# A change to a kernel

A Trainium2 kernel in raw Bass. Each change is traced through the code before it is run; then its result is given, and at the end why.

## The inputs

From the reference program:

~~~python
kernel_name = 'mk_vit_tower_postln_d1_tok_img256_r4_991035'
~~~

The reference program's inputs, by name, type and shape:

~~~text
x: float32 [16, 3, 128, 128]
L0_tok_conv_w: float32 [64, 3, 16, 16]
L0_tok_conv_b: float32 [64]
L0_tok_ln_w: float32 [64]
L0_tok_ln_b: float32 [64]
L0_tok_qkv_w: float32 [192, 64]
L0_tok_qkv_b: float32 [192]
L0_tok_proj_w: float32 [64, 64]
L0_tok_proj_b: float32 [64]
L0_tok_ff_w1: float32 [256, 64]
L0_tok_ff_b1: float32 [256]
L0_tok_ff_w2: float32 [64, 256]
L0_tok_ff_b2: float32 [64]
L0_attn_Wq: float32 [64, 64]
L0_attn_bq: float32 [64]
L0_attn_Wk: float32 [64, 64]
L0_attn_bk: float32 [64]
L0_attn_Wv: float32 [64, 64]
L0_attn_bv: float32 [64]
L0_attn_beta: float32 [2]
L0_ffn_ln1_w: float32 [64]
L0_ffn_ln2_w: float32 [64]
L0_ffn_wq: float32 [64, 64]
L0_ffn_wk: float32 [32, 64]
L0_ffn_wv: float32 [32, 64]
L0_ffn_wo: float32 [64, 64]
L0_ffn_router_w: float32 [8, 64]
L0_ffn_w1: float32 [8, 170, 64]
L0_ffn_w2: float32 [8, 64, 170]
L0_ffn_w3: float32 [8, 170, 64]
~~~

## The kernel

This version passes the check below. Parts that the changes do not touch are left out, as marked.

~~~python
from contextlib import ExitStack
import concourse.bass as bass
from concourse import mybir
ALU = mybir.AluOpType
ACT = mybir.ActivationFunctionType
AX = mybir.AxisListType.X
F32 = mybir.dt.float32
F32R = mybir.dt.float32r
BF16 = mybir.dt.bfloat16
P = 128
B, C, IMG, PATCH = 16, 3, 128, 16
GRID = IMG // PATCH
N = GRID * GRID
D = 64
HALF = 64
COLS = B * N * D // P
HC = COLS // 2
KCH = C * PATCH * PATCH // P
W8 = B // 2
HEADS, HD = 8, 8
FF = 256
FH, FHD, FKV = 4, 16, 2
NE, HID = 8, 170
REST = HID - P
PER = P // REST
RESTS = [list(range(e, min(e + PER, NE))) for e in range(0, NE, PER)]
CH = NE + len(RESTS)
DOWN = NE * D + NE * D
EPS = 1e-5
EPS_RMS = 1e-6
PACK_A = dict(ident=P, conv=KCH * D, conv_b=D, pos=N, ln_w=1, ln_b=1)
PACK_B = dict(ff1=FF, ff1_b=2, ff2=2 * D, ff2_b=1, wq=P, wk=P, wv=P, proj=P, bq=1, bk=1, bv=1, bp=1,
              head_mask=HEADS)
PACK_C = dict(aq=P, ak=P, av=P, abq=1, abk=1, abv=D, beta=2, cosines=2 * N,
              fq=P, fq_turned=P, fk=P, fk_turned=P, fv=2 * FKV * FHD, fo=P, router=NE, rope_cos=N, rope_sin=N,
              causal=FH * N, fhead_mask=FH, rank=NE, ln1=1, ln2=1)
PACK_D = dict(up=2 * CH * P)
PACK_E = dict(down=DOWN)
def width(pack):
    return sum(pack.values())
def columns(pack, name):
    at = 0
    for key, n in pack.items():
        if key == name:
            return slice(at, at + n)
        at += n
    raise KeyError(name)
def build(nc, x, pack_a, pack_b, pack_c, pack_d, pack_e, out):
    with ExitStack() as ctx:
        def sb(name, shape, dt=F32):
            return ctx.enter_context(nc.sbuf_tensor(name, shape, dt))
        made = {}
        def sem(name):
            if name not in made:
                made[name] = ctx.enter_context(nc.semaphore(name))
            return made[name]
        PS = ctx.enter_context(nc.psum_tensor("PS", [P, 8, 512], F32))
        A = sb("pack_a_sb", [P, width(PACK_A)])
        Bp = sb("pack_b_sb", [P, width(PACK_B)])
        Cp = sb("pack_c_sb", [P, width(PACK_C)])
        up_w = sb("up_w", [P, 2 * CH * P])
        up_hi = sb("up_hi", [P, 2 * CH * P], F32R)
        up_lo = sb("up_lo", [P, 2 * CH * P], F32R)
        down_w = sb("down_w", [P, DOWN])
        def a(name):
            return A[:, columns(PACK_A, name)]
        def b(name):
            return Bp[:, columns(PACK_B, name)]
        def c(name):
            return Cp[:, columns(PACK_C, name)]
        shared_x = sb("shared_x", [P, KCH * 1024])
        shared_p = sb("shared_p", [P, 4 * COLS])
        shared_f = sb("shared_f", [P, 4 * COLS])
        VO1 = 2 * W8 * 4 * P
        shared_h = sb("shared_h", [P, max(VO1 + W8 * HEADS * N, CH * 2 * COLS)])
        x_sb = shared_x[:, :].rearrange("q (k c) -> q k c", k=KCH)
        patches = shared_p[:, :].rearrange("q (k c) -> q k c", k=2)
        x_patches = shared_f[:, :].rearrange("q (k c) -> q k c", k=2)
# ... lines 79 to 93 left out
        h2 = sb("h2", [P, COLS])
        h3 = sb("h3", [P, COLS])
        q_diag = sb("q_diag", [P, W8, 2, N])
        kf = sb("kf", [P, COLS])
        vo = shared_h[:, 0:VO1].rearrange("q (p t c d) -> q p t c d", p=2, t=W8, c=4)
        k_heads = shared_h[:, VO1:VO1 + W8 * HEADS * N].rearrange("q (w h n) -> q w h n", w=W8, h=HEADS)
        top = sb("top", [P, 2, HEADS])
        shifted = sb("shifted", [P, 2, COLS])
        probs = sb("probs", [P, 2, COLS])
        recip = sb("recip", [HALF, 2, COLS])
        attended = sb("attended", [P, COLS])
        bias = sb("bias", [P, N])
        q2_diag = sb("q2_diag", [P, W8, 2, N])
        k2 = sb("k2", [P, COLS])
        v2 = sb("v2", [P, W8, D + 1])
        s2 = sb("s2", [P, COLS])
        s2_top = sb("s2_top", [P, W8])
        s2_shift = sb("s2_shift", [P, COLS])
        p2 = sb("p2", [P, 4, P])
        r2 = sb("r2", [P, W8])
# ... lines 114 to 118 left out
        rope = shared_f[:, :].rearrange("q (k c) -> q k c", k=4)
        kr = sb("kr", [P, COLS])
        q3_diag = sb("q3_diag", [P, W8, 2, N])
        VO3 = 2 * W8 * FKV * P
        vo3 = shared_x[:, 0:VO3].rearrange("q (p t c d) -> q p t c d", p=2, t=W8, c=FKV)
        k3_heads = shared_x[:, VO3:VO3 + W8 * FH * N].rearrange("q (w h n) -> q w h n", w=W8, h=FH)
        causal_bf = sb("causal_bf", [P, FH * N], BF16)
        ident_bf = sb("ident_bf", [P, P], BF16)
        attended3 = attended
# ... lines 128 to 131 left out
        xf = sb("xf", [P, 2, COLS], F32R)
        router_s = sb("router_s", [P, NE])
        router_hi = sb("router_hi", [P, NE], F32R)
        router_lo = sb("router_lo", [P, NE], F32R)
        gate = shared_p[:, 0:2 * COLS].rearrange("q (k c) -> q k c", k=2)
        hh = shared_h[:, 0:CH * 2 * COLS].rearrange("q (c s t) -> q c s t", c=CH, s=2)
        small = {k: sb("r_" + k, [P, 8, NE]) for k in
                 ("shift", "exp", "prob", "same1", "rank1", "one1", "prob2", "same2", "rank2", "one2",
# ... lines 140 to 142 left out
        weighted = shared_p[:, 2 * COLS:].rearrange("q (k e d) -> q k e d", k=2, e=NE)
# ... lines 144 to 146 left out
        def tiles(t):
            return t[:, :].rearrange("q (t d) -> q t d", d=D)
        def half(t, g):
            return t[:, g * HC:(g + 1) * HC]
        def diagonal(t, h2, p, g, chunks, step, wide, ones):
            row = t.shape[1]
            per = chunks * P
            return bass.AP(t, (HALF * h2) * row + p * W8 * per + g * 4 * per + h2 * wide + ones * D,
                           [[row, HALF], [per, 4], [step, chunks], [1, wide]])
        def vo_part(h2, p, g, ones=0):
            return diagonal(shared_h, h2, p, g, 4, P + 2 * HD, HD, ones)
        def vo3_part(h2, p, g, ones=0):
            return diagonal(shared_x, h2, p, g, FKV, P + 2 * FHD, FHD, ones)
        block = ctx.enter_context(nc.Block())
        @block.sync
        def _(sp):
            def load_x(k):
                ch, ph = k // 2, k % 2
                rows = x[:, ch].rearrange("b (i r) w -> b i (r w)", i=GRID)[:, :, ph * 1024:(ph + 1) * 1024]
                sp.dma_start(x_sb[:, k, :], rows).then_inc(sem(f"x_loaded{k}"), 16)
            sp.dma_start(A[:, :], pack_a).then_inc(sem("pack_a_loaded"), 16)
            for k in range(KCH):
                load_x(k)
            sp.dma_start(Bp[:, :], pack_b).then_inc(sem("pack_b_loaded"), 16)
            sp.dma_start(up_w[:, :], pack_d).then_inc(sem("up_w_loaded"), 16)
            sp.dma_start(Cp[:, :], pack_c).then_inc(sem("pack_c_loaded"), 16)
            sp.dma_start(down_w[:, :], pack_e).then_inc(sem("down_w_loaded"), 16)
            for s in range(2):
                sp.wait_ge(sem("out_normed"), s + 1)
                dst = out.rearrange("(s u p) n d -> s u (p n) d", s=2, p=2)[s].rearrange("u q d -> q u d")
                sp.dma_start(dst, out_sb[:, s]).then_inc(sem("stored"), 16)
            sp.wait_ge(sem("stored"), 32)
        @block.tensor
        def _(pe):
# ... lines 181 to 198 left out
                m.then_inc(sem("conv_summed"), 1)
            def ffn(name, src, u_banks):
                for g in range(2):
                    pe.wait_ge(sem(name + "_in"), g + 1)
                    for m in range(2):
                        for s in range(2):
                            r = slice(HALF * s, HALF * s + HALF)
                            t = mm(PS[:, u_banks[g] + s, m * HC:(m + 1) * HC], b("ff1")[r, m * P:(m + 1) * P],
                                   src[r, g * HC:(g + 1) * HC], start=True, stop=True)
                    t.then_inc(sem(name + "_up"), 1)
                for g in range(2):
                    pe.wait_ge(sem(name + "_gelu"), 2 * g + 2)
                    for s in range(2):
                        r = slice(HALF * s, HALF * s + HALF)
                        for m in range(2):
                            t = mm(PS[r, 6 + g, 0:HC], b("ff2")[:, m * D:(m + 1) * D],
                                   hidden[:, m, s, g * HC:(g + 1) * HC], start=(m == 0), stop=(m == 1))
                    t.then_inc(sem(name + "_down"), 1)
            def values(src, w, wide, bank, g):
                for u in (2 * g, 2 * g + 1):
                    at = (u % 2) * 2 * wide
                    t = mm(PS[:, bank, at:at + 2 * wide], src[:, u * P:(u + 1) * P], w, start=True, stop=True)
                return t
# ... lines 222 to 244 left out
            def scores1(w):
                if w % 4 == 0:
                    pe.wait_ge(sem("q1_act"), w // 4 + 1)
                    pe.wait_ge(sem("q1_dve"), w // 4 + 1)
                    pe.wait_ge(sem("k1_act"), w // 4 + 1)
                    pe.wait_ge(sem("k1_dve"), w // 4 + 1)
                if w >= 2:
                    pe.wait_ge(sem("att1_shifted"), w - 1)
                mm(PS[:, 6 + w % 2, :], q_diag[:, w].rearrange("q s n -> q (s n)"),
                   k_heads[:, w].rearrange("q h n -> q (h n)"), start=True, stop=True).then_inc(sem("att1_scores"), 1)
            def turn1(w):
                pe.wait_ge(sem("att1_shifted"), w + 1)
                if w >= 2:
                    pe.wait_ge(sem("att1_probs"), w - 1)
                for ch in range(4):
                    t = tp(PS[:, w % 2, ch * P:(ch + 1) * P], shifted[:, w % 2, ch * P:(ch + 1) * P], ident)
                t.then_inc(sem("att1_turned"), 1)
            def mix1(w):
                if w % 4 == 0:
                    pe.wait_ge(sem("v1_act"), w // 4 + 1)
                    pe.wait_ge(sem("v1_dve"), w // 4 + 1)
                pe.wait_ge(sem("att1_probs"), w + 1)
                for s in range(2):
                    at = ((w % 4) * 2 + s) * D
                    for ch in range(4):
                        t = mm(PS[:, 4 + w // 4, at:at + D], vo[:, w % 2, (w // 2) * 2 + s, ch],
                               probs[:, w % 2, ch * P + s * HALF:ch * P + (s + 1) * HALF],
                               start=(ch == 0), stop=(ch == 3))
                t.then_inc(sem("att1_mixed"), 1)
            pe.wait_ge(sem("vo_made"), 1)
            for w in range(W8 + 2):
# ... lines 276 to 278 left out
                    turn1(w - 1)
                if w >= 2:
                    mix1(w - 2)
            def project1(g):
                pe.wait_ge(sem("att1_ready"), g + 1)
                mm(PS[:, 2 + g, 0:HC], b("proj"), half(attended, g),
                   start=True, stop=True).then_inc(sem("proj_mm"), 1)
            project1(0)
            project1(1)
            ffn("ffn2", h2, (0, 4))
            pe.wait_ge(sem("pack_c_loaded"), 16)
            for g in range(2):
                pe.wait_ge(sem("h3_ready"), g + 1)
                cols = slice(g * HC, (g + 1) * HC)
                mm(PS[:, 4 * g, 0:HC], c("aq"), h3[:, cols], start=True, stop=True).then_inc(sem("q2_mm"), 1)
                mm(PS[:, 4 * g + 1, 0:HC], c("ak"), h3[:, cols], start=True, stop=True).then_inc(sem("k2_mm"), 1)
                values(h3, c("av"), D, 4 * g + 2, g).then_inc(sem("v2_mm"), 1)
                for u in (2 * g, 2 * g + 1):
# ... lines 297 to 346 left out
            def turn3(i):
                pe.wait_ge(sem("att3_shifted"), i + 1)
                if i >= 2:
                    pe.wait_ge(sem("att3_probs"), i - 1)
                for n in range(4):
                    t = tp(PS[:, 2 + 4 * (i % 2), n * P:(n + 1) * P], shifted[:, i % 2, n * P:(n + 1) * P], ident)
                t.then_inc(sem("att3_turned"), 1)
            def mix3(i):
                if i % 2 == 0:
                    pe.wait_ge(sem("v3_ready"), i // 2 + 1)
                pe.wait_ge(sem("att3_probs"), i + 1)
                for w in (2 * i, 2 * i + 1):
                    for s in range(2):
                        at = ((w % 4) * 2 + s) * D
                        for ch in range(FKV):
                            n = (w % 2) * FKV + ch
                            t = mm(PS[:, 3 + 4 * (w // 4), at:at + D], vo3[:, w % 2, (w // 2) * 2 + s, ch],
                                   probs[:, i % 2, n * P + s * HALF:n * P + (s + 1) * HALF],
                                   start=(ch == 0), stop=(ch == FKV - 1))
                t.then_inc(sem("att3_mixed"), 1)
            pe.wait_ge(sem("causal_made"), 1)
            pe.wait_ge(sem("ident_bf_made"), 1)
# ... lines 369 to 372 left out
                    turn3(i)
                if i >= 1:
                    mix3(i - 1)
            for g in range(2):
                pe.wait_ge(sem("att3_ready"), g + 1)
                values(attended3, c("fo"), D, 4 * g, g).then_inc(sem("fo_mm"), 1)
            for g in range(2):
                pe.wait_ge(sem("parts_ready"), g + 1)
# ... lines 381 to 393 left out
            for s in range(2):
                for ch in range(CH):
                    n = s * CH + ch
                    if n >= 2:
                        pe.wait_ge(sem("hh_ready"), n - 1)
                    for v in range(2):
                        at = (2 * ch + v) * P
                        mm(PS[:, 3 + 3 * (n % 2) + v, :], up_hi[:, at:at + P], xf[:, s, :], start=True, stop=False)
                        t = mm(PS[:, 3 + 3 * (n % 2) + v, :], up_lo[:, at:at + P], xf[:, s, :], start=False, stop=True)
                        t.then_inc(sem("up_mm"), 1)
            pe.wait_ge(sem("down_w_loaded"), 16)
            for n in range(8):
                s, u = n // 4, n % 4
                if n % 4 == 0:
                    pe.wait_ge(sem("hh_ready"), CH * (s + 1))
                if n == 3:
                    pe.wait_ge(sem("logits_read"), 1)
                if n >= 4:
                    pe.wait_ge(sem("tile_weighted"), n - 3)
                bank = (0, 1, 5, 2)[n % 4]
                tok = slice(u * P, (u + 1) * P)
                for ex in range(NE):
                    mm(PS[:, bank, ex * D:(ex + 1) * D], hh[:, ex, s, tok], down_w[:, ex * D:(ex + 1) * D],
                       start=(ex == 0), stop=False, skip_group_check=True)
                for r, experts in enumerate(RESTS):
                    cols = slice(experts[0] * D, (experts[-1] + 1) * D)
                    t = mm(PS[:, bank, cols], hh[:, NE + r, s, tok], down_w[:, NE * D + cols.start:NE * D + cols.stop],
                           start=False, stop=True, skip_group_check=True)
                t.then_inc(sem("down_mm"), 1)
        @block.scalar
        def _(act):
            f = nc.scalar.activation
            for k in range(KCH):
                act.wait_ge(sem("patches_turned"), 2 * k + 1)
                if k >= 2:
                    act.wait_ge(sem("conv_summed"), k - 1)
                f(patches[:, k % 2, 0:512], PS[:, 2 * (k % 2), :], ACT.Copy).then_inc(sem("patches_copied_act"), 1)
            def squares_of(name, src):
                for g in range(2):
                    act.wait_ge(sem(name + "_centred"), g + 1)
                    f(half(squares, g), half(src, g), ACT.Square).then_inc(sem(name + "_squared"), 1)
            def gelus(name, u_banks):
                for g in range(2):
                    act.wait_ge(sem(name + "_up"), g + 1)
                    for m in range(2):
                        f(hidden[:, m, :, g * HC:(g + 1) * HC],
                          PS[:, u_banks[g]:u_banks[g] + 2, m * HC:(m + 1) * HC],
                          ACT.Gelu_apprx_tanh, bias=b("ff1_b")[:, m:m + 1]).then_inc(sem(name + "_gelu"), 1)
# ... lines 442 to 448 left out
            for g in range(2):
# ... lines 450 to 459 left out
                if g == 0:
                    act.wait_ge(sem("vo_made"), 1)
                act.wait_ge(sem("v1_mm"), g + 1)
                src = PS[HALF:P, 4 + g, 0:HC].rearrange("q (t c e d) -> q t c e d", t=4, c=4, e=2)
                for h2_ in range(2):
# ... lines 465 to 467 left out
            for w in range(W8):
                act.wait_ge(sem("att1_turned"), w + 1)
                if w >= 2:
                    act.wait_ge(sem("att1_mixed"), w - 1)
                f(probs[:, w % 2, :], PS[:, w % 2, :], ACT.Exp, scale=scale1).then_inc(sem("att1_probs"), 1)
            gelus("ffn2", (0, 4))
            act.wait_ge(sem("pack_c_loaded"), 16)
            for g in range(2):
                ws = slice(4 * g, 4 * g + 4)
                cols = slice(g * HC, (g + 1) * HC)
                act.wait_ge(sem("q2_mm"), g + 1)
                for s in range(2):
                    r = slice(HALF * s, HALF * s + HALF)
# ... lines 481 to 483 left out
            for g in range(2):
                act.wait_ge(sem("att2_turned"), g + 1)
                f(p2[:, 2 * g:2 * g + 2, :], PS[:, 4 * g + 1, 0:HC].rearrange("q (u n) -> q u n", n=P),
                  ACT.Exp).then_inc(sem("att2_probs"), 1)
# ... lines 488 to 493 left out
            for g in range(2):
# ... lines 495 to 502 left out
                t.then_inc(sem("v3_ready"), 1)
                act.wait_ge(sem("kr_ready"), g + 1)
                for h in range(FH):
                    t = f(k3_heads[:, 4 * g:4 * g + 4, h, :], half(kr, g).rearrange("q (w n) -> q w n", n=N),
# ... lines 507 to 509 left out
            for i in range(4):
                act.wait_ge(sem("att3_turned"), i + 1)
                if i >= 2:
                    act.wait_ge(sem("att3_mixed"), i - 1)
                f(probs[:, i % 2, :], PS[:, 2 + 4 * (i % 2), :], ACT.Exp, scale=scale3).then_inc(sem("att3_probs"), 1)
            squares_of("rms2", h5)
            act.wait_ge(sem("parts_turned"), 1)
            f(xf[:, 0, :], PS[:, 1, :], ACT.Copy).then_inc(sem("xf_ready"), 1)
            act.wait_ge(sem("logits_read"), 1)
            f(small["exp"][:, :, :], small["shift"][:, :, :], ACT.Exp).then_inc(sem("router_exp"), 1)
            for n in range(2 * CH):
                act.wait_ge(sem("up_mm"), 2 * n + 1)
                if n >= 2:
                    act.wait_ge(sem("hh_ready"), n - 1)
                f(gate[:, n % 2, :], PS[:, 3 + 3 * (n % 2), :], ACT.Silu).then_inc(sem("gated"), 1)
            for s in range(2):
                act.wait_ge(sem("lnf_centred"), s + 1)
                f(half(squares, s), half(centred, s), ACT.Square).then_inc(sem("lnf_squared"), 1)
        @block.gpsimd
        def _(pool):
            g_ = nc.gpsimd
            g_.memset(minus_half[:, :], -0.5).then_inc(sem("minus_half_made"), 1)
            g_.memset(q_diag[:, :, :, :], 0.0)
            g_.memset(q2_diag[:, :, :, :], 0.0)
            g_.memset(q3_diag[:, :, :, :], 0.0)
            g_.memset(v2[:, :, D:D + 1], 1.0).then_inc(sem("zeros_made"), 1)
            g_.memset(vo[:, :, :, :, :], 0.0).then_inc(sem("vo_zero"), 1)
            for n in range(8):
                pool.wait_ge(sem("vo_zero"), n + 1)
                g_.memset(vo_part(n // 4, n // 2 % 2, n % 2, ones=1), 1.0).then_inc(sem("vo_zero"), 1)
            pool.wait_ge(sem("vo_zero"), 9)
            g_.memset(spare[:, 0:1], 0.0).then_inc(sem("vo_made"), 1)
            def powers(name):
                for g in range(2):
                    pool.wait_ge(sem(name + "_var"), g + 1)
                    g_.tensor_tensor(rstd[:, 4 * g:4 * g + 4], var[:, 4 * g:4 * g + 4],
                                     minus_half[:, 4 * g:4 * g + 4], ALU.pow).then_inc(sem(name + "_rstd"), 1)
            pool.wait_ge(sem("minus_half_made"), 1)
            powers("ln0")
            pool.wait_ge(sem("conv_summed"), KCH)
            g_.memset(vo3[:, :, :, :, :], 0.0).then_inc(sem("vo3_zero"), 1)
            for n in range(8):
                pool.wait_ge(sem("vo3_zero"), n + 1)
                g_.memset(vo3_part(n // 4, n // 2 % 2, n % 2, ones=1), 1.0).then_inc(sem("vo3_zero"), 1)
            pool.wait_ge(sem("vo3_zero"), 9)
            g_.memset(spare[:, 0:1], 0.0).then_inc(sem("vo3_made"), 1)
            pool.wait_ge(sem("pack_c_loaded"), 16)
            g_.tensor_scalar(router_s[:, :], c("router"), c("ln2"), None, ALU.mult).then_inc(sem("router_s"), 1)
            pool.wait_ge(sem("router_s"), 1)
            g_.tensor_copy(router_hi[:, :], router_s[:, :]).then_inc(sem("router_h"), 1)
            pool.wait_ge(sem("router_h"), 1)
            g_.tensor_tensor(router_lo[:, :], router_s[:, :], router_hi[:, :].bitcast(F32),
                             ALU.subtract).then_inc(sem("router_made"), 1)
            g_.tensor_copy(causal_bf[:, :], c("causal")).then_inc(sem("causal_made"), 1)
            g_.tensor_copy(ident_bf[:, :], a("ident")).then_inc(sem("ident_bf_made"), 1)
            pool.wait_ge(sem("up_w_loaded"), 16)
            g_.tensor_scalar(up_w[:, :], up_w[:, :], c("ln2"), None, ALU.mult).then_inc(sem("up_scaled"), 1)
            pool.wait_ge(sem("up_scaled"), 1)
            g_.tensor_copy(up_hi[:, :], up_w[:, :]).then_inc(sem("up_h"), 1)
            pool.wait_ge(sem("up_h"), 1)
            g_.tensor_tensor(up_lo[:, :], up_w[:, :], up_hi[:, :].bitcast(F32), ALU.subtract).then_inc(sem("up_split"), 1)
            powers("ln1")
            powers("rms1")
            for g in range(2):
                pool.wait_ge(sem("rope_q"), g + 1)
                for s in range(2):
                    r = slice(HALF * s, HALF * s + HALF)
                    cols = slice(g * HC, (g + 1) * HC)
                    if g or s:
                        pool.wait_ge(sem("q3_ready"), 2 * g + s)
                    g_.tensor_tensor(q3_diag[r, 4 * g:4 * g + 4, s, :],
                                     rope[r, 0, cols].rearrange("q (w n) -> q w n", n=N),
                                     rope[r, 1, cols].rearrange("q (w n) -> q w n", n=N), ALU.add)\
                        .then_inc(sem("q3_ready"), 1)
            pool.wait_ge(sem("q3_ready"), 4)
            powers("rms2")
            pool.wait_ge(sem("rms2_centred"), 2)
            g_.tensor_tensor(h45[:, :], h4[:, :], h5[:, :], ALU.add).then_inc(sem("h45_ready"), 1)
            powers("lnf")
        @block.vector
        def _(ve):
# ... lines 591 to 615 left out
            def group(k):
                ve.wait_ge(sem(f"x_loaded{k}"), 16)
                if k >= 2:
                    ve.wait_ge(sem("patches_turned"), 2 * k - 2)
                v.tensor_copy(x_patches[:, k % 2, :].rearrange("q (j r w) -> q j r w", j=GRID, r=8),
                              x_sb[:, k, :].rearrange("q (r j w) -> q j r w", r=8, j=GRID)).then_inc(sem("x_grouped"), 1)
# ... lines 622 to 627 left out
                    ve.wait_ge(sem("conv_summed"), k - 1)
# ... lines 629 to 631 left out
            ve.wait_ge(sem("conv_summed"), KCH)
# ... lines 633 to 650 left out
            for g in range(2):
# ... lines 652 to 669 left out
                t.then_inc(sem("v1_dve"), 1)
            def shift(name, bank, n):
                ve.wait_ge(sem(name + "_scores"), n + 1)
                if n >= 2:
                    ve.wait_ge(sem(name + "_turned"), n - 1)
                rows = PS[:, bank, :].rearrange("q (h n) -> q h n", n=N)
                v.reduce_max(top[:, n % 2, :], rows, AX).then_inc(sem(name + "_top"), 1)
                ve.wait_ge(sem(name + "_top"), n + 1)
                v.tensor_tensor(shifted[:, n % 2, :].rearrange("q (h n) -> q h n", n=N), rows,
                                top[:, n % 2, :].unsqueeze(2).to_broadcast([P, 8, N]), ALU.subtract)\
                    .then_inc(sem(name + "_shifted"), 1)
            def divide(name, bank, g, dst):
                ve.wait_ge(sem(name + "_mixed"), (4 if name == "att1" else 2) * (g + 1))
                v.reciprocal(recip[:, g, :], PS[HALF:P, bank, :]).then_inc(sem(name + "_recip"), 1)
                ve.wait_ge(sem(name + "_recip"), g + 1)
                for s in range(2):
                    t = v.tensor_tensor(dst[HALF * s:HALF * s + HALF, g * HC:(g + 1) * HC].rearrange("q (w n) -> q w n", n=N),
                                        PS[0:HALF, bank, :].rearrange("q (w s n) -> q w s n", s=2, n=N)[:, :, s],
                                        recip[:, g, :].rearrange("q (w s n) -> q w s n", s=2, n=N)[:, :, s], ALU.mult)
                t.then_inc(sem(name + "_ready"), 1)
            for w in range(W8):
                shift("att1", 6 + w % 2, w)
                if w == 6:
                    divide("att1", 4, 0, attended)
            divide("att1", 5, 1, attended)
            ve.wait_ge(sem("proj_bias_made"), 1)
            for g in range(2):
                ve.wait_ge(sem("proj_mm"), g + 1)
                v.scalar_tensor_tensor(out=half(h2, g), in0=PS[:, 2 + g, 0:HC], scalar=proj_bias[:, 0:1],
                                       in1=half(h0, g), op0=ALU.add, op1=ALU.add).then_inc(sem("ffn2_in"), 1)
            ve.wait_ge(sem("pack_c_loaded"), 16)
            v.tensor_scalar(bias[:, :], c("cosines")[:, N:2 * N], c("beta")[:, 1:2], None, ALU.mult).then_inc(sem("bias_part"), 1)
            ve.wait_ge(sem("bias_part"), 1)
            v.scalar_tensor_tensor(out=bias[:, :], in0=c("cosines")[:, 0:N], scalar=c("beta")[:, 0:1], in1=bias[:, :],
                                   op0=ALU.mult, op1=ALU.add).then_inc(sem("bias_made"), 1)
            for g in range(2):
                ve.wait_ge(sem("ffn2_down"), g + 1)
                v.scalar_tensor_tensor(out=half(h3, g), in0=PS[:, 6 + g, 0:HC], scalar=b("ff2_b"),
                                       in1=half(h2, g), op0=ALU.add, op1=ALU.add).then_inc(sem("h3_ready"), 1)
            for g in range(2):
                cols = slice(g * HC, (g + 1) * HC)
# ... lines 711 to 753 left out
            for g in range(2):
# ... lines 755 to 764 left out
                ve.wait_ge(sem("rope_k"), g + 1)
                v.tensor_tensor(half(kr, g), rope[:, 2, cols], rope[:, 3, cols], ALU.add).then_inc(sem("kr_ready"), 1)
            for i in range(4):
                shift("att3", (0, 4, 1, 5)[i], i)
            divide("att3", 3, 0, attended3)
            divide("att3", 7, 1, attended3)
            for g in range(2):
                ve.wait_ge(sem("fo_mm"), g + 1)
                v.tensor_tensor(half(h5, g), PS[:, 4 * g, 0:HC], half(h4, g), ALU.add).then_inc(sem("rms2_centred"), 1)
            normalise("rms2", h5, lambda g: tiles(h5n)[:, 4 * g:4 * g + 4], EPS_RMS)
            for g in range(2):
# ... lines 776 to 783 left out
            ve.wait_ge(sem("parts_turned"), 1)
            v.tensor_copy(xf[:, 1, :], PS[:, 5, :]).then_inc(sem("xf_ready"), 1)
            def spread(name):
                return few[name][:, :].unsqueeze(2).to_broadcast([P, 8, NE])
# ... lines 788 to 794 left out
            def top_of(dst, src):
                return lambda: v.reduce_max(few[dst][:, :], small[src][:, :, :], AX)
            def pair(dst, x0, x1, op):
                return lambda: v.tensor_tensor(small[dst][:, :, :], small[x0][:, :, :], x1, op)
            def few_pair(dst, x0, x1, op):
                return lambda: v.tensor_tensor(few[dst][:, :], few[x0][:, :], few[x1][:, :], op)
# ... lines 801 to 824 left out
            for n in range(2 * CH):
                s, ch = n // CH, n % CH
                ve.wait_ge(sem("gated"), n + 1)
                ve.wait_ge(sem("up_mm"), 2 * n + 2)
                v.tensor_tensor(hh[:, ch, s, :], PS[:, 4 + 3 * (n % 2), :], gate[:, n % 2, :], ALU.mult)\
                    .then_inc(sem("hh_ready"), 1)
                if n < len(router_steps):
                    if n == 0:
# ... lines 833 to 835 left out
                    router_steps[n]().then_inc(routed, 1)
            ve.wait_ge(routed, len(router_steps) + 1)
            for s in range(2):
                for u in range(4):
                    n = 4 * s + u
                    ve.wait_ge(sem("down_mm"), n + 1)
                    v.tensor_tensor(weighted[:, n % 2], PS[:, (0, 1, 5, 2)[n % 4], :].rearrange("q (e d) -> q e d", d=D),
                                    small["weights"][:, 2 * u + s, :].unsqueeze(2).to_broadcast([P, NE, D]), ALU.mult)\
                        .then_inc(sem("tile_weighted"), 1)
                    ve.wait_ge(sem("tile_weighted"), n + 1)
# ... lines 846 to 865 left out
def layouts(np, t):
    def w(name):
        return np.asarray(t[name])
    def both(m):
        return np.concatenate([m, m], axis=0)
    def diag(m):
        n = m.shape[1]
        z = np.zeros((P, 2 * n), np.float32)
        z[:D, :n] = m
        z[D:, n:] = m
        return z
    def col(vec):
        return both(vec.reshape(D, 1))
    def row(vec):
        return np.broadcast_to(vec.reshape(1, -1), (P, vec.size))
    def pack(names, parts):
        assert {k: v.shape[1] for k, v in parts.items()} == names, \
            {k: v.shape for k, v in parts.items() if v.shape[1] != names.get(k)}
        return np.ascontiguousarray(np.concatenate([parts[k] for k in names], axis=1))
# ... lines 885 to 890 left out
        ident=np.eye(P, dtype=np.float32), conv=conv, conv_b=row(w("L0_tok_conv_b")), pos=both(pe.T),
# ... lines 892 to 913 left out
    pack_c = pack(PACK_C, dict(
# ... lines 915 to 920 left out
        rope_cos=both(np.tile(cos, (FH, 1))), rope_sin=both(np.tile(sign * sin, (FH, 1))),
        causal=both(np.tile(causal, (1, FH))),
        fhead_mask=(feature // FHD == np.arange(FH)[None, :]).astype(np.float32),
        rank=row(np.arange(NE, 0, -1).astype(np.float32)), ln1=col(w("L0_ffn_ln1_w")), ln2=col(w("L0_ffn_ln2_w"))))
    up = np.zeros((CH, 2, P, D), np.float32)
    down = np.zeros((P, DOWN), np.float32)
    w2 = w("L0_ffn_w2").transpose(0, 2, 1)
    for v, name in enumerate(("L0_ffn_w1", "L0_ffn_w3")):
        up[:NE, v] = w(name)[:, :P]
        for r, experts in enumerate(RESTS):
            for n, ex in enumerate(experts):
                up[NE + r, v, n * REST:(n + 1) * REST] = w(name)[ex, P:]
    for ex in range(NE):
        down[:, ex * D:(ex + 1) * D] = w2[ex, :P]
        n = ex % PER
        down[n * REST:(n + 1) * REST, (NE + ex) * D:(NE + ex + 1) * D] = w2[ex, P:]
    pack_d = np.ascontiguousarray(both(up.reshape(2 * CH * P, D).T))
    return dict(x=np.ascontiguousarray(w("x")), pack_a=pack_a, pack_b=pack_b, pack_c=pack_c, pack_d=pack_d, pack_e=down)
def kernel(**inputs):
    import numpy as np
    import concourse.bacc as bacc
    from concourse.bass_utils import run_bass_kernel_spmd
    nc = bacc.Bacc("TRN2", target_bir_lowering=False, num_devices=1)
    arrays, args = {}, []
    for name, arr in layouts(np, inputs).items():
        arrays[name + "_dram"] = arr
        args.append(nc.dram_tensor(name + "_dram", arr.shape, mybir.dt.from_np(arr.dtype), kind="ExternalInput").ap())
    args.append(nc.dram_tensor("out_dram", (B, N, D), F32, kind="ExternalOutput").ap())
    build(nc, *args)
    r = run_bass_kernel_spmd(nc, [arrays], core_ids=[0])
    return r.results[0]["out_dram"]
~~~

## The check

Each version is built for the chip and then run in the instruction-level simulator with its race detector on. The run must end, and the outputs must be finite and agree with the reference within bounds. A version can fail by a data race, a semaphore race, a deadlock, NaN or inf, wrong values, a read of memory that it has not written, or a refusal by the build. The simulator fills memory that was never written with NaN and refuses most reads of bytes that still belong to an earlier tile. The race detector takes semaphore waits and drains, with what follows from them, as order. Queue order serves between TensorE's matmuls and transposes, except in the row-tile case below; on another engine it does not order a compute instruction's write after an earlier compute instruction's read, whatever the distance. It also counts as data races, when nothing orders them, two engines on one PSUM bank and 32-partition quadrant, reads included; two matmuls from different row tiles of one tiling mode into one bank and quadrant; and two Pool instructions in which different Q7 cores both read or both write the same 16 partitions, the cores being counted from each operand's start partition. A wait on an engine's compute instruction covers its earlier compute instructions. Most reads of SBUF or PSUM bytes last written under another tensor's name are refused, padding included.

## Change 1, to the kernel above

~~~diff
--- before.py
+++ after.py
@@ -21,11 +21,11 @@
 FF = 256
 FH, FHD, FKV = 4, 16, 2
 NE, HID = 8, 170
-REST = HID - P
-PER = P // REST
-RESTS = [list(range(e, min(e + PER, NE))) for e in range(0, NE, PER)]
-CH = NE + len(RESTS)
-DOWN = NE * D + NE * D
+CH = -(-NE * HID // P)
+UPBUF = 3
+def experts_of(chunk):
+    return range(chunk * P // HID, min((chunk * P + P - 1) // HID, NE - 1) + 1)
+DOWN_AT = [D * sum(len(experts_of(ch)) for ch in range(n)) for n in range(CH + 1)]
 EPS = 1e-5
 EPS_RMS = 1e-6
 PACK_A = dict(ident=P, conv=KCH * D, conv_b=D, pos=N, ln_w=1, ln_b=1)
@@ -35,7 +35,7 @@
               fq=P, fq_turned=P, fk=P, fk_turned=P, fv=2 * FKV * FHD, fo=P, router=NE, rope_cos=N, rope_sin=N,
               causal=FH * N, fhead_mask=FH, rank=NE, ln1=1, ln2=1)
 PACK_D = dict(up=2 * CH * P)
-PACK_E = dict(down=DOWN)
+PACK_E = dict(down=DOWN_AT[CH])
 def width(pack):
     return sum(pack.values())
 def columns(pack, name):
@@ -61,7 +61,7 @@
         up_w = sb("up_w", [P, 2 * CH * P])
         up_hi = sb("up_hi", [P, 2 * CH * P], F32R)
         up_lo = sb("up_lo", [P, 2 * CH * P], F32R)
-        down_w = sb("down_w", [P, DOWN])
+        down_w = sb("down_w", [P, DOWN_AT[CH]])
         def a(name):
             return A[:, columns(PACK_A, name)]
         def b(name):
@@ -71,8 +71,7 @@
         shared_x = sb("shared_x", [P, KCH * 1024])
         shared_p = sb("shared_p", [P, 4 * COLS])
         shared_f = sb("shared_f", [P, 4 * COLS])
-        VO1 = 2 * W8 * 4 * P
-        shared_h = sb("shared_h", [P, max(VO1 + W8 * HEADS * N, CH * 2 * COLS)])
+        shared_h = sb("shared_h", [P, CH * 2 * COLS])
         x_sb = shared_x[:, :].rearrange("q (k c) -> q k c", k=KCH)
         patches = shared_p[:, :].rearrange("q (k c) -> q k c", k=2)
         x_patches = shared_f[:, :].rearrange("q (k c) -> q k c", k=2)
@@ -95,18 +94,19 @@
         h3 = sb("h3", [P, COLS])
         q_diag = sb("q_diag", [P, W8, 2, N])
         kf = sb("kf", [P, COLS])
-        vo = shared_h[:, 0:VO1].rearrange("q (p t c d) -> q p t c d", p=2, t=W8, c=4)
-        k_heads = shared_h[:, VO1:VO1 + W8 * HEADS * N].rearrange("q (w h n) -> q w h n", w=W8, h=HEADS)
+        k_heads = shared_h[:, 0:W8 * HEADS * N].rearrange("q (w h n) -> q w h n", w=W8, h=HEADS)
+        vo = sb("vo", [P, 2, W8, 4, 2, HD + 1])
+        r1 = sb("r1", [P, W8, HEADS])
         top = sb("top", [P, 2, HEADS])
         shifted = sb("shifted", [P, 2, COLS])
         probs = sb("probs", [P, 2, COLS])
-        recip = sb("recip", [HALF, 2, COLS])
         attended = sb("attended", [P, COLS])
         bias = sb("bias", [P, N])
         q2_diag = sb("q2_diag", [P, W8, 2, N])
         k2 = sb("k2", [P, COLS])
         v2 = sb("v2", [P, W8, D + 1])
         s2 = sb("s2", [P, COLS])
+        on = s2[:, :].rearrange("q (w d) -> q w d", d=D)
         s2_top = sb("s2_top", [P, W8])
         s2_shift = sb("s2_shift", [P, COLS])
         p2 = sb("p2", [P, 4, P])
@@ -119,9 +119,8 @@
         rope = shared_f[:, :].rearrange("q (k c) -> q k c", k=4)
         kr = sb("kr", [P, COLS])
         q3_diag = sb("q3_diag", [P, W8, 2, N])
-        VO3 = 2 * W8 * FKV * P
-        vo3 = shared_x[:, 0:VO3].rearrange("q (p t c d) -> q p t c d", p=2, t=W8, c=FKV)
-        k3_heads = shared_x[:, VO3:VO3 + W8 * FH * N].rearrange("q (w h n) -> q w h n", w=W8, h=FH)
+        vo3 = sb("vo3", [P, 2, W8, FKV, 2, FHD + 1])
+        k3_heads = shared_x[:, 0:W8 * FH * N].rearrange("q (w h n) -> q w h n", w=W8, h=FH)
         causal_bf = sb("causal_bf", [P, FH * N], BF16)
         ident_bf = sb("ident_bf", [P, P], BF16)
         attended3 = attended
@@ -133,7 +132,7 @@
         router_s = sb("router_s", [P, NE])
         router_hi = sb("router_hi", [P, NE], F32R)
         router_lo = sb("router_lo", [P, NE], F32R)
-        gate = shared_p[:, 0:2 * COLS].rearrange("q (k c) -> q k c", k=2)
+        gate = shared_f[:, 0:UPBUF * COLS].rearrange("q (k c) -> q k c", k=UPBUF)
         hh = shared_h[:, 0:CH * 2 * COLS].rearrange("q (c s t) -> q c s t", c=CH, s=2)
         small = {k: sb("r_" + k, [P, 8, NE]) for k in
                  ("shift", "exp", "prob", "same1", "rank1", "one1", "prob2", "same2", "rank2", "one2",
@@ -148,15 +147,12 @@
             return t[:, :].rearrange("q (t d) -> q t d", d=D)
         def half(t, g):
             return t[:, g * HC:(g + 1) * HC]
-        def diagonal(t, h2, p, g, chunks, step, wide, ones):
-            row = t.shape[1]
-            per = chunks * P
-            return bass.AP(t, (HALF * h2) * row + p * W8 * per + g * 4 * per + h2 * wide + ones * D,
-                           [[row, HALF], [per, 4], [step, chunks], [1, wide]])
-        def vo_part(h2, p, g, ones=0):
-            return diagonal(shared_h, h2, p, g, 4, P + 2 * HD, HD, ones)
-        def vo3_part(h2, p, g, ones=0):
-            return diagonal(shared_x, h2, p, g, FKV, P + 2 * FHD, FHD, ones)
+        def vo_part(h2, p, g):
+            return vo[HALF * h2:HALF * h2 + HALF, p, 4 * g:4 * g + 4, :, h2, 0:HD]
+        def vo3_part(h2, p, g):
+            return vo3[HALF * h2:HALF * h2 + HALF, p, 4 * g:4 * g + 4, :, h2, 0:FHD]
+        UP_BANKS = (3, 6, 0)
+        DOWN_BANKS = (5, 2, 3, 4)
         block = ctx.enter_context(nc.Block())
         @block.sync
         def _(sp):
@@ -264,12 +260,13 @@
                     pe.wait_ge(sem("v1_act"), w // 4 + 1)
                     pe.wait_ge(sem("v1_dve"), w // 4 + 1)
                 pe.wait_ge(sem("att1_probs"), w + 1)
+                wide = 2 * (HD + 1)
                 for s in range(2):
-                    at = ((w % 4) * 2 + s) * D
+                    r = slice(HALF * s, HALF * s + HALF)
                     for ch in range(4):
-                        t = mm(PS[:, 4 + w // 4, at:at + D], vo[:, w % 2, (w // 2) * 2 + s, ch],
-                               probs[:, w % 2, ch * P + s * HALF:ch * P + (s + 1) * HALF],
-                               start=(ch == 0), stop=(ch == 3))
+                        at = ((w % 4) * 4 + ch) * wide
+                        t = mm(PS[r, 4 + w // 4, at:at + wide], probs[:, w % 2, ch * P + s * HALF:ch * P + (s + 1) * HALF],
+                               vo[:, w % 2, (w // 2) * 2 + s, ch].rearrange("q e d -> q (e d)"), start=True, stop=True)
                 t.then_inc(sem("att1_mixed"), 1)
             pe.wait_ge(sem("vo_made"), 1)
             for w in range(W8 + 2):
@@ -279,12 +276,21 @@
                     turn1(w - 1)
                 if w >= 2:
                     mix1(w - 2)
+            def mixed_to_features(name, bank, g):
+                pe.wait_ge(sem(name + "_divided"), g + 1)
+                for w in range(4 * g, 4 * g + 4):
+                    for s in range(2):
+                        r = slice(HALF * s, HALF * s + HALF)
+                        t = mm(PS[r, bank, (w % 4) * N:(w % 4 + 1) * N], on[r, w, :], ident[r, r], start=True, stop=True)
+                t.then_inc(sem(name + "_back"), 1)
             def project1(g):
                 pe.wait_ge(sem("att1_ready"), g + 1)
                 mm(PS[:, 2 + g, 0:HC], b("proj"), half(attended, g),
                    start=True, stop=True).then_inc(sem("proj_mm"), 1)
-            project1(0)
-            project1(1)
+            for g in range(2):
+                mixed_to_features("att1", g, g)
+            for g in range(2):
+                project1(g)
             ffn("ffn2", h2, (0, 4))
             pe.wait_ge(sem("pack_c_loaded"), 16)
             for g in range(2):
@@ -355,14 +361,16 @@
                 if i % 2 == 0:
                     pe.wait_ge(sem("v3_ready"), i // 2 + 1)
                 pe.wait_ge(sem("att3_probs"), i + 1)
+                wide = 2 * (FHD + 1)
                 for w in (2 * i, 2 * i + 1):
                     for s in range(2):
-                        at = ((w % 4) * 2 + s) * D
+                        r = slice(HALF * s, HALF * s + HALF)
                         for ch in range(FKV):
                             n = (w % 2) * FKV + ch
-                            t = mm(PS[:, 3 + 4 * (w // 4), at:at + D], vo3[:, w % 2, (w // 2) * 2 + s, ch],
+                            at = ((w % 4) * FKV + ch) * wide
+                            t = mm(PS[r, 3 + 4 * (w // 4), at:at + wide],
                                    probs[:, i % 2, n * P + s * HALF:n * P + (s + 1) * HALF],
-                                   start=(ch == 0), stop=(ch == FKV - 1))
+                                   vo3[:, w % 2, (w // 2) * 2 + s, ch].rearrange("q e d -> q (e d)"), start=True, stop=True)
                 t.then_inc(sem("att3_mixed"), 1)
             pe.wait_ge(sem("causal_made"), 1)
             pe.wait_ge(sem("ident_bf_made"), 1)
@@ -373,6 +381,8 @@
                     turn3(i)
                 if i >= 1:
                     mix3(i - 1)
+            for g in range(2):
+                mixed_to_features("att3", 2 + 4 * g, g)
             for g in range(2):
                 pe.wait_ge(sem("att3_ready"), g + 1)
                 values(attended3, c("fo"), D, 4 * g, g).then_inc(sem("fo_mm"), 1)
@@ -394,31 +404,29 @@
             for s in range(2):
                 for ch in range(CH):
                     n = s * CH + ch
-                    if n >= 2:
-                        pe.wait_ge(sem("hh_ready"), n - 1)
+                    if n >= UPBUF:
+                        pe.wait_ge(sem("hh_ready"), n - UPBUF + 1)
                     for v in range(2):
                         at = (2 * ch + v) * P
-                        mm(PS[:, 3 + 3 * (n % 2) + v, :], up_hi[:, at:at + P], xf[:, s, :], start=True, stop=False)
-                        t = mm(PS[:, 3 + 3 * (n % 2) + v, :], up_lo[:, at:at + P], xf[:, s, :], start=False, stop=True)
+                        mm(PS[:, UP_BANKS[n % UPBUF] + v, :], up_hi[:, at:at + P], xf[:, s, :], start=True, stop=False)
+                        t = mm(PS[:, UP_BANKS[n % UPBUF] + v, :], up_lo[:, at:at + P], xf[:, s, :], start=False, stop=True)
                         t.then_inc(sem("up_mm"), 1)
             pe.wait_ge(sem("down_w_loaded"), 16)
             for n in range(8):
                 s, u = n // 4, n % 4
                 if n % 4 == 0:
                     pe.wait_ge(sem("hh_ready"), CH * (s + 1))
-                if n == 3:
+                if n == 1:
                     pe.wait_ge(sem("logits_read"), 1)
                 if n >= 4:
                     pe.wait_ge(sem("tile_weighted"), n - 3)
-                bank = (0, 1, 5, 2)[n % 4]
+                bank = DOWN_BANKS[n % 4]
                 tok = slice(u * P, (u + 1) * P)
-                for ex in range(NE):
-                    mm(PS[:, bank, ex * D:(ex + 1) * D], hh[:, ex, s, tok], down_w[:, ex * D:(ex + 1) * D],
-                       start=(ex == 0), stop=False, skip_group_check=True)
-                for r, experts in enumerate(RESTS):
-                    cols = slice(experts[0] * D, (experts[-1] + 1) * D)
-                    t = mm(PS[:, bank, cols], hh[:, NE + r, s, tok], down_w[:, NE * D + cols.start:NE * D + cols.stop],
-                           start=False, stop=True, skip_group_check=True)
+                for ch in range(CH):
+                    ex = experts_of(ch)
+                    t = mm(PS[:, bank, ex[0] * D:(ex[-1] + 1) * D], hh[:, ch, s, tok],
+                           down_w[:, DOWN_AT[ch]:DOWN_AT[ch + 1]],
+                           start=(ch == 0), stop=(ch == CH - 1), skip_group_check=True)
                 t.then_inc(sem("down_mm"), 1)
         @block.scalar
         def _(act):
@@ -470,6 +478,9 @@
                 if w >= 2:
                     act.wait_ge(sem("att1_mixed"), w - 1)
                 f(probs[:, w % 2, :], PS[:, w % 2, :], ACT.Exp, scale=scale1).then_inc(sem("att1_probs"), 1)
+            for g in range(2):
+                act.wait_ge(sem("att1_back"), g + 1)
+                f(half(attended, g), PS[:, g, 0:HC], ACT.Copy).then_inc(sem("att1_ready"), 1)
             gelus("ffn2", (0, 4))
             act.wait_ge(sem("pack_c_loaded"), 16)
             for g in range(2):
@@ -512,6 +523,9 @@
                 if i >= 2:
                     act.wait_ge(sem("att3_mixed"), i - 1)
                 f(probs[:, i % 2, :], PS[:, 2 + 4 * (i % 2), :], ACT.Exp, scale=scale3).then_inc(sem("att3_probs"), 1)
+            for g in range(2):
+                act.wait_ge(sem("att3_back"), g + 1)
+                f(half(attended3, g), PS[:, 2 + 4 * g, 0:HC], ACT.Copy).then_inc(sem("att3_ready"), 1)
             squares_of("rms2", h5)
             act.wait_ge(sem("parts_turned"), 1)
             f(xf[:, 0, :], PS[:, 1, :], ACT.Copy).then_inc(sem("xf_ready"), 1)
@@ -519,9 +533,9 @@
             f(small["exp"][:, :, :], small["shift"][:, :, :], ACT.Exp).then_inc(sem("router_exp"), 1)
             for n in range(2 * CH):
                 act.wait_ge(sem("up_mm"), 2 * n + 1)
-                if n >= 2:
-                    act.wait_ge(sem("hh_ready"), n - 1)
-                f(gate[:, n % 2, :], PS[:, 3 + 3 * (n % 2), :], ACT.Silu).then_inc(sem("gated"), 1)
+                if n >= UPBUF:
+                    act.wait_ge(sem("hh_ready"), n - UPBUF + 1)
+                f(gate[:, n % UPBUF, :], PS[:, UP_BANKS[n % UPBUF], :], ACT.Silu).then_inc(sem("gated"), 1)
             for s in range(2):
                 act.wait_ge(sem("lnf_centred"), s + 1)
                 f(half(squares, s), half(centred, s), ACT.Square).then_inc(sem("lnf_squared"), 1)
@@ -533,11 +547,11 @@
             g_.memset(q2_diag[:, :, :, :], 0.0)
             g_.memset(q3_diag[:, :, :, :], 0.0)
             g_.memset(v2[:, :, D:D + 1], 1.0).then_inc(sem("zeros_made"), 1)
-            g_.memset(vo[:, :, :, :, :], 0.0).then_inc(sem("vo_zero"), 1)
-            for n in range(8):
-                pool.wait_ge(sem("vo_zero"), n + 1)
-                g_.memset(vo_part(n // 4, n // 2 % 2, n % 2, ones=1), 1.0).then_inc(sem("vo_zero"), 1)
-            pool.wait_ge(sem("vo_zero"), 9)
+            g_.memset(vo[:, :, :, :, :, :], 0.0).then_inc(sem("vo_zero"), 1)
+            for h2_ in range(2):
+                pool.wait_ge(sem("vo_zero"), h2_ + 1)
+                g_.memset(vo[HALF * h2_:HALF * h2_ + HALF, :, :, :, h2_, HD:HD + 1], 1.0).then_inc(sem("vo_zero"), 1)
+            pool.wait_ge(sem("vo_zero"), 3)
             g_.memset(spare[:, 0:1], 0.0).then_inc(sem("vo_made"), 1)
             def powers(name):
                 for g in range(2):
@@ -546,12 +560,11 @@
                                      minus_half[:, 4 * g:4 * g + 4], ALU.pow).then_inc(sem(name + "_rstd"), 1)
             pool.wait_ge(sem("minus_half_made"), 1)
             powers("ln0")
-            pool.wait_ge(sem("conv_summed"), KCH)
-            g_.memset(vo3[:, :, :, :, :], 0.0).then_inc(sem("vo3_zero"), 1)
-            for n in range(8):
-                pool.wait_ge(sem("vo3_zero"), n + 1)
-                g_.memset(vo3_part(n // 4, n // 2 % 2, n % 2, ones=1), 1.0).then_inc(sem("vo3_zero"), 1)
-            pool.wait_ge(sem("vo3_zero"), 9)
+            g_.memset(vo3[:, :, :, :, :, :], 0.0).then_inc(sem("vo3_zero"), 1)
+            for h2_ in range(2):
+                pool.wait_ge(sem("vo3_zero"), h2_ + 1)
+                g_.memset(vo3[HALF * h2_:HALF * h2_ + HALF, :, :, :, h2_, FHD:FHD + 1], 1.0).then_inc(sem("vo3_zero"), 1)
+            pool.wait_ge(sem("vo3_zero"), 3)
             g_.memset(spare[:, 0:1], 0.0).then_inc(sem("vo3_made"), 1)
             pool.wait_ge(sem("pack_c_loaded"), 16)
             g_.tensor_scalar(router_s[:, :], c("router"), c("ln2"), None, ALU.mult).then_inc(sem("router_s"), 1)
@@ -678,20 +691,20 @@
                 v.tensor_tensor(shifted[:, n % 2, :].rearrange("q (h n) -> q h n", n=N), rows,
                                 top[:, n % 2, :].unsqueeze(2).to_broadcast([P, 8, N]), ALU.subtract)\
                     .then_inc(sem(name + "_shifted"), 1)
-            def divide(name, bank, g, dst):
+            def divide(name, bank, g, heads, size):
                 ve.wait_ge(sem(name + "_mixed"), (4 if name == "att1" else 2) * (g + 1))
-                v.reciprocal(recip[:, g, :], PS[HALF:P, bank, :]).then_inc(sem(name + "_recip"), 1)
+                mix = PS[:, bank, 0:4 * heads * (size + 1)].rearrange("q (w h d) -> q w h d", w=4, h=heads)
+                rec = r1[:, 4 * g:4 * g + 4, 0:heads]
+                v.reciprocal(rec, mix[:, :, :, size]).then_inc(sem(name + "_recip"), 1)
                 ve.wait_ge(sem(name + "_recip"), g + 1)
-                for s in range(2):
-                    t = v.tensor_tensor(dst[HALF * s:HALF * s + HALF, g * HC:(g + 1) * HC].rearrange("q (w n) -> q w n", n=N),
-                                        PS[0:HALF, bank, :].rearrange("q (w s n) -> q w s n", s=2, n=N)[:, :, s],
-                                        recip[:, g, :].rearrange("q (w s n) -> q w s n", s=2, n=N)[:, :, s], ALU.mult)
-                t.then_inc(sem(name + "_ready"), 1)
+                v.tensor_tensor(on[:, 4 * g:4 * g + 4, :].rearrange("q w (h d) -> q w h d", h=heads), mix[:, :, :, 0:size],
+                                rec.unsqueeze(3).to_broadcast([P, 4, heads, size]), ALU.mult)\
+                    .then_inc(sem(name + "_divided"), 1)
             for w in range(W8):
                 shift("att1", 6 + w % 2, w)
                 if w == 6:
-                    divide("att1", 4, 0, attended)
-            divide("att1", 5, 1, attended)
+                    divide("att1", 4, 0, HEADS, HD)
+            divide("att1", 5, 1, HEADS, HD)
             ve.wait_ge(sem("proj_bias_made"), 1)
             for g in range(2):
                 ve.wait_ge(sem("proj_mm"), g + 1)
@@ -766,8 +779,8 @@
                 v.tensor_tensor(half(kr, g), rope[:, 2, cols], rope[:, 3, cols], ALU.add).then_inc(sem("kr_ready"), 1)
             for i in range(4):
                 shift("att3", (0, 4, 1, 5)[i], i)
-            divide("att3", 3, 0, attended3)
-            divide("att3", 7, 1, attended3)
+            divide("att3", 3, 0, FH, FHD)
+            divide("att3", 7, 1, FH, FHD)
             for g in range(2):
                 ve.wait_ge(sem("fo_mm"), g + 1)
                 v.tensor_tensor(half(h5, g), PS[:, 4 * g, 0:HC], half(h4, g), ALU.add).then_inc(sem("rms2_centred"), 1)
@@ -826,7 +839,7 @@
                 s, ch = n // CH, n % CH
                 ve.wait_ge(sem("gated"), n + 1)
                 ve.wait_ge(sem("up_mm"), 2 * n + 2)
-                v.tensor_tensor(hh[:, ch, s, :], PS[:, 4 + 3 * (n % 2), :], gate[:, n % 2, :], ALU.mult)\
+                v.tensor_tensor(hh[:, ch, s, :], PS[:, UP_BANKS[n % UPBUF] + 1, :], gate[:, n % UPBUF, :], ALU.mult)\
                     .then_inc(sem("hh_ready"), 1)
                 if n < len(router_steps):
                     if n == 0:
@@ -839,7 +852,7 @@
                 for u in range(4):
                     n = 4 * s + u
                     ve.wait_ge(sem("down_mm"), n + 1)
-                    v.tensor_tensor(weighted[:, n % 2], PS[:, (0, 1, 5, 2)[n % 4], :].rearrange("q (e d) -> q e d", d=D),
+                    v.tensor_tensor(weighted[:, n % 2], PS[:, DOWN_BANKS[n % 4], :].rearrange("q (e d) -> q e d", d=D),
                                     small["weights"][:, 2 * u + s, :].unsqueeze(2).to_broadcast([P, NE, D]), ALU.mult)\
                         .then_inc(sem("tile_weighted"), 1)
                     ve.wait_ge(sem("tile_weighted"), n + 1)
@@ -922,18 +935,16 @@
         causal=both(np.tile(causal, (1, FH))),
         fhead_mask=(feature // FHD == np.arange(FH)[None, :]).astype(np.float32),
         rank=row(np.arange(NE, 0, -1).astype(np.float32)), ln1=col(w("L0_ffn_ln1_w")), ln2=col(w("L0_ffn_ln2_w"))))
-    up = np.zeros((CH, 2, P, D), np.float32)
-    down = np.zeros((P, DOWN), np.float32)
+    up = np.zeros((2, CH * P, D), np.float32)
+    down = np.zeros((P, DOWN_AT[CH]), np.float32)
     w2 = w("L0_ffn_w2").transpose(0, 2, 1)
     for v, name in enumerate(("L0_ffn_w1", "L0_ffn_w3")):
-        up[:NE, v] = w(name)[:, :P]
-        for r, experts in enumerate(RESTS):
-            for n, ex in enumerate(experts):
-                up[NE + r, v, n * REST:(n + 1) * REST] = w(name)[ex, P:]
-    for ex in range(NE):
-        down[:, ex * D:(ex + 1) * D] = w2[ex, :P]
-        n = ex % PER
-        down[n * REST:(n + 1) * REST, (NE + ex) * D:(NE + ex + 1) * D] = w2[ex, P:]
+        up[v, :NE * HID] = w(name).reshape(NE * HID, D)
+    up = up.reshape(2, CH, P, D).transpose(1, 0, 2, 3)
+    for ch in range(CH):
+        for n, ex in enumerate(experts_of(ch)):
+            r0, r1 = max(ch * P, ex * HID), min((ch + 1) * P, (ex + 1) * HID)
+            down[r0 - ch * P:r1 - ch * P, DOWN_AT[ch] + n * D:DOWN_AT[ch] + (n + 1) * D] = w2[ex, r0 - ex * HID:r1 - ex * HID]
     pack_d = np.ascontiguousarray(both(up.reshape(2 * CH * P, D).T))
     return dict(x=np.ascontiguousarray(w("x")), pack_a=pack_a, pack_b=pack_b, pack_c=pack_c, pack_d=pack_d, pack_e=down)
 def kernel(**inputs):
~~~

### Trace

1. Hunks, in order.
- Constants: `CH = -(-NE * HID // P)`, `UPBUF`, `experts_of`, `DOWN_AT`; pack E and `down_w` resized.
- `shared_h` shrinks, `k_heads` moves to its start, `vo` gets its own tensor, `r1` and `on` (a view of `s2`) appear, `recip` goes.
- `vo3` gets its own tensor, `k3_heads` moves to the start of `shared_x`, `gate` moves to `shared_f` with three slots.
- `vo_part` and `vo3_part` become slices; `UP_BANKS = (3, 6, 0)`, `DOWN_BANKS = (5, 2, 3, 4)`.
- `mix1`/`mix3` swap operands; `mixed_to_features` uses banks 0, 1 and 2, 6 and `_back` semaphores.
- Up loop goes to three bank pairs; down loop gets new banks and chunks, with the `logits_read` wait at n == 1.
- ACT copies `attended` and gates in three slots; Pool memsets change and its `conv_summed` wait goes.
- DVE `divide`, hh product and weighting follow; host packing follows.

2. Constants. COLS = 512, HC = 256, KCH = 6. 8·170 = 1360 rows give CH = 11, as 8 + 3 did before. Experts per chunk are 1, 2, 2, 2, 1, 2, 2, 2, 1, 2, 1, which is 18, so `down_w` has 1152 columns. In floats per partition the growth is -1024 - 1024 + 1152 + 1088 + 64 + 128 = 384, or 1536 bytes. The total cannot be formed because declarations are left out.

3. Host rows. `up[v, :NE * HID]` places expert rows consecutively and the last 48 rows stay zero. For ch = 1, experts 0 and 1: expert 0 has r0 = 128, r1 = 170, filling down rows 0..41; expert 1 has 170..256, filling 42..127. For ch = 10, expert 7 gives 1280..1360, rows 0..79. This matches hh's chunks. In a bank the first matmul has start=True on columns 0:64, and the later ones lack it. The Trainium skill's PSUM page says the first clears the bits of the whole bank, so fresh columns overwrite and shared experts add. Values close.

4. `mix1`. lhsT is probs [128 keys of two heads, 64 queries], rhs is `vo[...]` as 18 columns, output PS[r, 4 + w//4, at:at+18]. The last offset is 15·18 = 270, ending at 288 of 512. K is 128, so no row tiles are involved. `vo` is zero outside the (h2, h2) block, with a one at index HD, so each head gets its sum. `divide` reads 0:288 as w, h, 9. For `mix3` the last end is 7·34 + 34 = 272, equal to 4·4·17. Bank 4 is read after `att1_mixed` ≥ 4 while mixes 4..7 go to bank 5. Closed.

5. Pool. `vo_zero` reaches 1, then the loop waits 1 and 2, then 3 is awaited; three increments exist. Partition halves are separated by these waits, so different Q7 cores do not overlap unordered. `vo3` no longer shares bytes with x, so losing the `conv_summed` wait frees nothing. Is `vo[:, :, :, :, :, :]` legal with five free dimensions? It is contiguous and can be one run; whether the builder folds it is not shown. This remains a small build risk.

6. `mixed_to_features`. `on[r, w, :]` and `ident[r, r]` have K = 64, so s = 0 and s = 1 are different row tiles. Their outputs are partitions 0..63 and 64..127, hence different quadrants. Bank 0 or 1 was last read by ACT's Exp; mix1(7) waited `att1_probs` ≥ 8. Bank 2 or 6 likewise follows `att3_probs` ≥ 4. ffn2 rewrites bank 1 after project1(1) waited `att1_ready` ≥ 2, set by ACT's copy. Closed.

7. `on` over `s2`. Attention 1 reads it on PE, then `att1_back`, `att1_ready`, `proj_mm` and `ffn2_in` lead to attention 2. Attention 3's division is behind `att3_mixed`, downstream of attention 2. `r1` is written by the reciprocal before `_recip` is awaited. `k3_heads` is written long after the x reads, under the same tensor name. `gate` over `rope`: Pool's reads precede `q3_ready` and DVE's precede `kr_ready`; both feed scores that precede the up phase. The detail of scores3 is left out, but its data needs them.

8. Up loop, banks: n = 0 uses 3, 4; n = 1 uses 6, 7; n = 2 uses 0, 1. Bank 0's h5 read precedes `parts_ready`; bank 1's ACT copy produces `xf`, which the up matmuls read, though the wait on it is in lines left out. n = 3 waits `hh_ready` ≥ 1: product 0 read bank 4 and waited `gated` ≥ 1, so ACT had read bank 3. ACT's gate slot has the matching wait. Middle, n = 12: waits 10, covering product 9, the former user of banks 3, 4. Closed inside the loop.

9. End of the up loop. n = 19 has 19 % 3 = 1, banks 6, 7; n = 20 banks 0, 1; n = 21 has 21 % 3 = 0, banks 3, 4. The last wait is `hh_ready` ≥ 21 - 3 + 1 = 19, so products 0..18 are done and 19, 20, 21 may be pending.

10. Does the down loop respect those banks? n = 0: `pe.wait_ge(sem("hh_ready"), CH * (s + 1))` is 11, already met by 19; bank 5, free. n = 1: `logits_read` ≥ 1, met long before because ACT awaits it ahead of all gates; bank 2. n = 2: no wait applies (2 % 4 ≠ 0, not 1, below 4), and `bank = DOWN_BANKS[n % 4]` is 3. n = 3: again none, bank 4. The wait for 22 comes only at n = 4.

11. The readers of up step 21 are ACT's `f(gate[:, n % UPBUF, :], PS[:, UP_BANKS[n % UPBUF], :], ACT.Silu)` on bank 3 after `up_mm` ≥ 43, and DVE's product on bank 4 after `gated` ≥ 22 and `up_mm` ≥ 44. Their completion is signalled by `gated` and `hh_ready` = 22. PE observes neither before down n = 2 and n = 3. The `down_w_loaded` wait concerns a DMA. In the earlier form, up banks 3, 4, 6, 7 and down banks 0, 1, 5, 2 were disjoint, so no such wait was needed.

12. Effect. PE may overwrite bank 3 while ACT reads it, and bank 4 before DVE multiplies by it. The Trainium skill's PSUM page says TensorE writing while another engine accesses the same bank and quadrant raises a collision and gives wrong data. Even if down n = 0 and 1 take long enough in time, nothing orders the accesses.

13. Remaining places. For n ≥ 4, `tile_weighted` ≥ n - 3 covers the former bank user: n = 4 waits for tile 0, bank 5. The weighting reads the same `DOWN_BANKS`. No circular wait appears: depth three only relaxes PE and ACT. Closed.

14. Weighing. The missing order between up step 21's reads of banks 3 and 4 and down tiles 2 and 3 is present on every schedule for the race detector. Wrong values could follow but rank behind it. The folded memset and the unseen space total are lesser build risks. The forecast is a data race on PSUM bank 3, then bank 4.

Verdict before the run: it fails with a data race (chance of passing: 4 in 100).

### Result

The version failed with a data race.

~~~text
PsumBankConflict: PSUM bank conflict (core 0): PE WRITE(PS) and the earlier Activation READ(PS) both use PSUM bank 3, partitions 0-31, and nothing orders them: the earlier instruction is Activation instruction #100 and engine PE is only synchronized with Activation instructions through #97.
Prior Instruction I-1055 : ACT Activation wait:S[hh_ready]>=19 out=[dt.float32@shared_f_set:[[2048, 128], [1, 512]]] in=[dt.float32@PS_set+1536:[[4096, 128], [1, 512]], 0, 1, 0] func=ActivationFunctionType.Silu  update:S[gated]++1
Current Instruction I-770 :  PE Matmult out=[dt.float32@PS_set+1536:[[4096, 128], [1, 64]]] in=[dt.float32@down_w_set:[[1152, 128], [1, 64]], dt.float32@shared_h_set+256:[[11264, 128], [1, 128]]] start_tensor_calc=True stop_tensor_calc=False tile_size=(128, 128) tile_position=(0, 0) 
~~~

## Trying a fix

Step 11 found this: I-770 is down tile 2 on bank 3, I-1055 (#100) gate 21; `hh_ready` ≥ 19 reaches #97, gate 18. Count 22 follows the bank 4 product, which follows the gate, so one wait at tile 2 frees banks 3 and 4.

~~~diff
--- before.py
+++ after.py
@@ -419,4 +419,6 @@
                 if n == 1:
                     pe.wait_ge(sem("logits_read"), 1)
+                if n == 2:
+                    pe.wait_ge(sem("hh_ready"), 2 * CH)
                 if n >= 4:
                     pe.wait_ge(sem("tile_weighted"), n - 3)
~~~

`hh_ready` reaches exactly 22, and its last product waited for `gated` ≥ 22, so both readers finish before tiles 2 and 3 write. The up loop and the router steps printed need no down tile, so no circular wait should arise. No space is added. The remaining risk is wrong values or a later hazard in the repacked weights, hidden until now; the packing and bank reuse recount correctly, so passing is likely. Chance of passing: 90 in 100.

The patched version passed the check.

The pass confirms the added wait at tile 2, and with it the rest of the change under this check; the patched version was not run on a chip. The patch cures the fault. Tiles 2 and 3 lose their overlap with the last up products; tiles 0 and 1 keep theirs. In the up loop only ACT reads tile 2's bank, but its wait counts `hh_ready`, so it also covers the product whose bank tile 3 writes. The try's claim that no circular wait arises rested partly on router lines that are left out; the run that ended settles it. The later wait at n = 4 becomes redundant.

## Why change 1 failed

The rule is that of the Trainium skill's PSUM page and the check: PE may not write a bank and quadrant that another engine is still reading, and queue order on PE does not speak for ACT or DVE. Before the change the two bank sets were disjoint, so no wait for the last up readers was needed. The hardware does not arbitrate, so a chip could give wrong data when ACT or DVE lags.

The trace in hindsight. Steps 9 to 11 decided it, and they hold. Recounted, the change gives the same 18 expert blocks and 384 floats of growth, and the last columns end at 288 and 272. The patched version's pass settles the doubts of steps 2 and 5: space suffices and the memset with five free dimensions builds. Bank 4, named in step 12, is not in the message; the same added wait covers it. Steps 7 and 8 rested partly on left-out lines, for `scores3` and for the wait on `xf`.

To carry over. When a change makes two phases share PSUM banks that were disjoint before, take the semaphore counts that the later phase's engine has awaited and check that they, with what follows from them, cover the other engines' final accesses of the earlier phase, reads included, on each reused bank and quadrant. A deeper buffer leaves more of those reads pending at the loop's end.
